# A change to a kernel

A Trainium2 kernel in raw Bass. Each change is traced through the code before it is run; then its result is given, and at the end why.

## The inputs

From the reference program:

~~~python
kernel_name = 'mk_seq_postln_d2_jaxref_r8_988a43'
~~~

The reference program's inputs, by name, type and shape:

~~~text
L0_attn_x: float32 [2, 1024, 256]
L0_attn_w_qkv: float32 [768, 256]
L0_attn_w_out: float32 [256, 256]
L0_attn_b_out: float32 [256]
L0_ffn_w_gate: int8 [256, 1024]
L0_ffn_w_up: int8 [256, 1024]
L0_ffn_w_down: int8 [1024, 256]
L0_ffn_s_gate: float32 [1024]
L0_ffn_s_up: float32 [1024]
L0_ffn_s_down: float32 [256]
L1_attn_wqkv: float32 [768, 256]
L1_attn_wg: float32 [256, 256]
L1_attn_wo: float32 [256, 256]
L1_attn_gn_weight: float32 [4]
L1_attn_gn_bias: float32 [4]
L1_ffn_gate_w: float32 [64, 256]
L1_ffn_experts_w1: float32 [64, 176, 256]
L1_ffn_experts_w2: float32 [64, 256, 176]
L1_ffn_shared_gate_up: float32 [704, 256]
L1_ffn_shared_down: float32 [256, 352]
~~~

## The kernel

This version passes the check below. Parts that the changes do not touch are left out, as marked.

~~~python
from contextlib import ExitStack
import concourse.bass as bass
from concourse import mybir
F32 = mybir.dt.float32
BF16 = mybir.dt.bfloat16
F16 = mybir.dt.float16
I8 = mybir.dt.int8
I32 = mybir.dt.int32
U32 = mybir.dt.uint32
ALU = mybir.AluOpType
ACT = mybir.ActivationFunctionType
AX = mybir.AxisListType
P = 128
BATCH, SEQ, E = 2, 1024, 256
TOK = BATCH * SEQ
KT = E // P
NT = TOK // P
CH = 512
NCH = TOK // CH
EPS = 1e-5
CREDIT = 1
H0, D0 = 16, 16
G0 = 4
GROUPS = BATCH * H0 // G0
KTS = SEQ // P
QC = SEQ // CH
PARTS = 3
PAIRS = ((0, 0), (0, 1), (1, 0), (1, 1), (0, 2), (2, 0))
STACK = len(PAIRS) * D0
ROWS = STACK + PARTS
SCALE0 = float(D0) ** -0.5
def scope(nc, ctx, tag):
    made = []
    def sb(name, shape, dt=F32):
        return ctx.enter_context(nc.sbuf_tensor(f"{tag}_{name}", shape, dt))
    def ps(name, shape=(P, CH), dt=F32):
        return ctx.enter_context(nc.psum_tensor(f"{tag}_{name}", list(shape), dt))
    def sem(name):
        made.append(nc.alloc_semaphore(f"{tag}_{name}"))
        return made[-1]
    def clear():
        if made:
            nc.clear_and_free_semaphores(made)
            nc.all_engine_barrier()
    ctx.callback(clear)
    return sb, ps, sem
def attend(nc, a, keep):
    with ExitStack() as ctx:
        sb, ps, sem = scope(nc, ctx, "attn")
        x, x_t, ident, ident_bf, o_tok = (keep[n] for n in ("x", "x_t", "ident", "ident_bf", "o_tok"))
        QT = CH // P
        QB = CH // 32
        NB = G0 * QT
        UNITS = GROUPS * QC
        STEPS = UNITS * KTS
        SCORES = UNITS * NB
        BUFS, BANKS, SLOTS = 3, 3, 6
        AHEAD = NB + 8
        LOADS = 2 * len(PAIRS)
        w_qk = sb("w_qk", [P, KT, 2 * E])
        w_v = sb("w_v", [P, KT, E])
        bias = sb("bias", [P, E])
        parts = sb("parts", [P, SLOTS, PARTS, CH], BF16)
        rest = sb("rest", [P, 2, CH])
        q_st = [sb(f"q_st{i}", [P, G0, SEQ], BF16) for i in range(BUFS)]
        k_st = [sb(f"k_st{i}", [P, G0, SEQ], BF16) for i in range(BUFS)]
        v_st = sb("v_st", [P, BATCH, KTS, H0, 2 * D0])
        probs = [sb(f"probs{i}", [P, G0, CH]) for i in range(2)]
        neg = [sb(f"neg{i}", [P, NB, KTS]) for i in range(2)]
        neg_rest = sb("neg_rest", [P, NB, KTS])
        neg_parts = sb("neg_parts", [P, NB, 32], BF16)
        neg_rows = [sb(f"neg_rows{i}", [P, CH], BF16) for i in range(2)]
        least = sb("least", [P, NB])
        gap = sb("gap", [P, NB, KTS])
# ... lines 75 to 81 stand in the diff
        st_ps = [ps(f"st{i}") for i in range(BANKS)]
        o_ps = ps("o")
        mx_ps = [ps(f"mx{i}", (P, 2 * CH)) for i in range(2)]
        loaded = [sem(f"loaded{c}") for c in range(NCH)]
        weights, v_weights, x_in, ready, biased = (sem(n) for n in (
            "weights", "v_weights", "x_in", "ready", "biased"))
        projected, high_done, rest_done, mid_done, low_done = (sem(n) for n in (
            "projected", "high_done", "rest_done", "mid_done", "low_done"))
        saved = [sem(f"saved{i}") for i in range(SLOTS)]
        v_done, v_kept = sem("v_done"), sem("v_kept")
        stack = [sem(f"stack{i}") for i in range(BUFS)]
        marked = sem("marked")
        scored, maxed = sem("scored"), sem("maxed")
        neg_chain, neg_split, neg_turned, neg_out = (sem(n) for n in (
            "neg_chain", "neg_split", "neg_turned", "neg_out"))
        neg_in = [sem(f"neg_in{i}") for i in range(2)]
        least_in, gap_in, wj_in = sem("least_in"), sem("gap_in"), sem("wj_in")
# ... lines 99 to 106 stand in the diff
        ring, slot = [], {}
        def claim(*what):
            slot[what] = len(ring)
            ring.append(what)
        def dealt(s):
            first = AHEAD + 2 * s
            return range(min(first, SCORES), min(first + 2, SCORES))
        for n in range(NB + 2):
            claim("score", n)
        claim("neg", 0)
        for n in range(NB + 2, AHEAD):
            claim("score", n)
        for s in range(STEPS):
            for n in dealt(s):
                claim("score", n)
            if s % KTS == 5 and s // KTS + 1 < UNITS:
                claim("neg", s // KTS + 1)
        block = ctx.enter_context(nc.Block())
        @block.sync
        def _(sp):
            def save(n):
                c, m = blocks[n]
                qk, half, b, cc = m // 2, m % 2, c // QC, c % QC
                sp.wait_ge(low_done, n + 1)
                for p in range(2):
                    sp.dma_start(a["parts"][2 * (2 * b + half) + p, qk, :, :, cc * CH:(cc + 1) * CH]
                                 .rearrange("a r t -> r a t"),
                                 parts[64 * p:64 * p + 64, n % SLOTS]).then_inc(saved[n % SLOTS], 16)
            def load_stack(g):
                for n in range(4 * (g // 2), 4 * (g // 2) + 4):
                    sp.wait_ge(saved[n % SLOTS], 32 * saves[n])
                if g >= BUFS:
                    sp.wait_ge(st_made, (g - BUFS + 1) * QC * KTS * G0)
                for j, (qp, kp) in enumerate(PAIRS):
                    rows = slice(D0 * j, D0 * j + D0)
                    sp.dma_start(k_st[g % BUFS][rows], a["parts"][g, 1, kp].rearrange("(h d) t -> d h t", d=D0)
                                 ).then_inc(stack[g % BUFS], 16)
                    sp.dma_start(q_st[g % BUFS][rows], a["parts"][g, 0, qp].rearrange("(h d) t -> d h t", d=D0)
                                 ).then_inc(stack[g % BUFS], 16)
            def place_neg(m):
                g, c = m // QC, m % QC
                sp.wait_ge(neg_out, m + 1)
                for h in range(G0):
                    sp.dma_start(q_st[g % BUFS][96:P, h, c * CH:(c + 1) * CH],
                                 neg_rows[m % 2][32 * h:32 * h + 32]).then_inc(neg_in[m % 2], 16)
            def place_wj(m):
                sp.wait_ge(wj_in, m + 1)
                sp.dma_start(a["wj"][m], wj[m % 2][:]).then_inc(wj_saved[m % 2], 16)
                sp.wait_ge(wj_saved[m % 2], 16 * (m // 2 + 1))
                if m >= 2:
                    sp.wait_ge(coef_in, m - 1)
                for h in range(G0):
                    sp.dma_start(wq[m % 2][32 * h:32 * h + 32].rearrange("r (t a) k -> r t a k", a=4),
                                 a["wj"][m].rearrange("(a r) (t h) k -> h r t a k", r=32, h=G0)[h]
                                 ).then_inc(wq_in[m % 2], 16)
            sp.dma_start(w_qk[:], a["w_qk"].rearrange("(k p) n -> p k n", p=P)).then_inc(weights, 16)
            for c in range(NCH):
                sp.dma_start(x_t[:, :, c * CH:(c + 1) * CH],
                             a["x_t"].rearrange("(k p) n -> p k n", p=P)[:, :, c * CH:(c + 1) * CH]
                             ).then_inc(loaded[c], 16)
            for n in range(len(blocks)):
                save(n)
                if n == 3:
                    load_stack(0)
                if n == 5:
                    load_stack(1)
                if n == 11:
                    load_stack(2)
            sp.wait_ge(ready, 10)
            for i in range(1, BUFS):
                sp.dma_start(k_st[i][STACK:P], k_st[0][STACK:P]).then_inc(marked, 16)
            sp.dma_start(x[:], a["x"].rearrange("(t p) n -> p t n", p=P)).then_inc(x_in, 16)
            sp.dma_start(bias[:], a["b_out"].partition_broadcast(P)).then_inc(x_in, 16)
            place_neg(0)
            place_wj(0)
            for m in range(1, UNITS):
                if m % QC == 1 and m >= 2 * QC - 1 and m // QC + BUFS - 1 < GROUPS:
                    load_stack(m // QC + BUFS - 1)
                place_neg(m)
                place_wj(m)
            for i in range(BUFS):
                sp.wait_ge(stack[i], 16 * LOADS * len(range(i, GROUPS, BUFS)))
        @block.gpsimd
        def _(pool):
            done = 0
            def ordered(instruction):
                nonlocal done
                instruction.then_inc(ready, 1)
                done += 1
                pool.wait_ge(ready, done)
            ordered(pool.memset(v_st[:], 1.0))
            for m in (ident_bf, ident):
                ordered(pool.memset(m[:], 0.0))
                ordered(pool.affine_select(out=m[:], in_=m[:], compare_op=ALU.not_equal, fill=1.0,
                                           base=0, pattern=[[-1, P]], channel_multiplier=1))
            ordered(pool.memset(neg_parts[:], 0.0))
            marks = k_st[0][STACK:P].rearrange("r h (j k) -> r h j k", k=P)
            ordered(pool.memset(marks, 0.0))
            for part in range(PARTS):
                ordered(pool.affine_select(out=marks, in_=marks, compare_op=ALU.not_equal, fill=1.0,
                                           base=-KTS * part, pattern=[[0, G0], [-1, KTS], [0, P]],
                                           channel_multiplier=1))
            ordered(pool.memset(keep["neg_half"][:], -0.5))
            def split_neg(m):
                now = neg[m % 2]
                part = [neg_parts[:, :, j * KTS:(j + 1) * KTS] for j in range(PARTS)]
                pool.wait_ge(maxed, m * NB + NB)
                if m:
                    pool.wait_ge(neg_turned, m)
                pool.tensor_copy(part[0], now[:]).then_inc(neg_chain, 1)
                pool.wait_ge(neg_chain, 3 * m + 1)
                pool.tensor_tensor(neg_rest[:], now[:], part[0], ALU.subtract).then_inc(neg_chain, 1)
                pool.wait_ge(neg_chain, 3 * m + 2)
                pool.tensor_copy(part[1], neg_rest[:]).then_inc(neg_chain, 1)
                pool.wait_ge(neg_chain, 3 * m + 3)
                pool.tensor_tensor(part[2], neg_rest[:], part[1], ALU.subtract).then_inc(neg_split, 1)
                pool.wait_ge(least_in, m + 1)
                if m:
                    pool.wait_ge(wj_in, m)
                pool.tensor_tensor(gap[:], least[:].unsqueeze(2).to_broadcast([P, NB, KTS]), now[:],
                                   ALU.subtract).then_inc(gap_in, 1)
# ... lines 228 to 236 stand in the diff
                pool.wait_ge(sum_chain, 3 * u + 1)
                pool.tensor_tensor(prod[:, 0:4], prod[:, 0:4], prod[:, 4:8], ALU.add).then_inc(sum_chain, 1)
# ... lines 239 to 255 stand in the diff
            def project(n):
                c, m = blocks[n]
                pe.wait_ge(loaded[c], 16)
                if n >= BANKS:
                    pe.wait_ge(rest_done, n - BANKS + 1)
                for k in range(KT):
                    mm = pe.matmul(st_ps[n % BANKS][:], w_qk[:, k, m * P:(m + 1) * P],
                                   x_t[:, k, c * CH:(c + 1) * CH], start=(k == 0), stop=(k == KT - 1))
                mm.then_inc(projected, 1)
            def project_v(t):
                n = len(blocks) + t
                if t < BANKS:
                    pe.wait_ge(rest_done, n - BANKS + 1)
                else:
                    pe.wait_ge(v_kept, t - BANKS + 1)
                for k in range(KT):
                    mm = pe.matmul(st_ps[n % BANKS][:, 0:E], x_t[:, k, t * P:(t + 1) * P], w_v[:, k, :],
                                   start=(k == 0), stop=(k == KT - 1))
                mm.then_inc(v_done, 1)
            def free_slot(r):
                if r >= 2:
                    kind, n = ring[r - 2]
                    pe.wait_ge(maxed if kind == "score" else neg_out, n + 1)
                return mx_ps[r % 2]
            def score(n):
                m, i = n // NB, n % NB
                g, c = m // QC, m % QC
                qt, h = i // G0, i % G0
                if i == 0 and c == 0:
                    pe.wait_ge(stack[g % BUFS], 16 * LOADS * (g // BUFS + 1))
                bank = free_slot(slot["score", n])
                q = q_st[g % BUFS][0:STACK, h, c * CH + qt * P:c * CH + (qt + 1) * P]
                for half in range(2):
                    mm = pe.matmul(bank[:, half * CH:(half + 1) * CH], q,
                                   k_st[g % BUFS][0:STACK, h, half * CH:(half + 1) * CH], start=True, stop=True)
                mm.then_inc(scored, 1)
            def turn_neg(m):
                bank = free_slot(slot["neg", m])
                pe.wait_ge(neg_split, m + 1)
                for qt in range(QT):
                    mm = pe.transpose(bank[:].bitcast(BF16)[:, qt * P:(qt + 1) * P],
                                      neg_parts[:, qt * G0:(qt + 1) * G0].rearrange("p h r -> p (h r)"), ident_bf[:])
                mm.then_inc(neg_turned, 1)
            def scores_t(s, h):
                u, kt = s // KTS, s % KTS
                g, c = u // QC, u % QC
                n = s * G0 + h
                if n >= BANKS:
                    pe.wait_ge(exp_done, n - BANKS + 1)
                pe.matmul(st_ps[n % BANKS][:], k_st[g % BUFS][:, h, kt * P:(kt + 1) * P],
                          q_st[g % BUFS][:, h, c * CH:(c + 1) * CH], start=True, stop=True).then_inc(st_made, 1)
            def pv(s):
                u, kt = s // KTS, s % KTS
                g = u // QC
                b, head = g // 4, G0 * (g % 4)
                if s:
                    pe.wait_ge(pv_kept, s)
                pe.wait_ge(exp_done, G0 * (s + 1))
                for h in range(G0):
                    mm = pe.matmul(o_ps[32 * h:32 * h + 32, :], v_st[:, b, kt, head + h], probs[s % 2][:, h],
                                   start=True, stop=True)
                mm.then_inc(pv_done, 1)
            pe.wait_ge(weights, 16)
            for n in range(len(blocks)):
                project(n)
            pe.wait_ge(v_weights, 16)
            for t in range(NT):
                project_v(t)
                score(t)
            pe.wait_ge(ready, 11)
            score(NB)
            score(NB + 1)
            turn_neg(0)
            for n in range(NB + 2, AHEAD):
                score(n)
            pe.wait_ge(v_kept, NT)
            pe.wait_ge(marked, 16 * (BUFS - 1))
            for s in range(STEPS):
                u, kt = s // KTS, s % KTS
                if kt == 0:
                    pe.wait_ge(neg_in[u % 2], 16 * G0 * (u // 2 + 1))
                deal = list(dealt(s))
                scores_t(s, 0)
                scores_t(s, 1)
                for n in deal[0:1]:
                    score(n)
                scores_t(s, 2)
                if s >= 1:
                    pv(s - 1)
                scores_t(s, 3)
                for n in deal[1:2]:
                    score(n)
                if kt == 5 and u + 1 < UNITS:
                    turn_neg(u + 1)
            pv(STEPS - 1)
        @block.scalar
        def _(act):
            act.dma_start(w_v[:], a["w_v"].rearrange("(k p) n -> p k n", p=P)).then_inc(v_weights, 16)
            for n in range(len(blocks)):
                act.wait_ge(projected, n + 1)
                if n >= SLOTS:
                    act.wait_ge(saved[n % SLOTS], 32 * saves[n - SLOTS])
                act.activation(parts[:, n % SLOTS, 0], st_ps[n % BANKS][:], ACT.Copy).then_inc(high_done, 1)
            act.wait_ge(ready, 1)
            for t in range(NT):
                act.wait_ge(v_done, t + 1)
                act.activation(v_st[:, t // KTS, t % KTS, :, 0:D0],
                               st_ps[(len(blocks) + t) % BANKS][:, 0:E].rearrange("p (h d) -> p h d", d=D0),
                               ACT.Copy).then_inc(v_kept, 1)
            def keep_neg(m):
                act.wait_ge(neg_turned, m + 1)
                if m >= 2:
                    act.wait_ge(neg_in[m % 2], 16 * G0 * (m // 2))
                act.activation(neg_rows[m % 2][:], mx_ps[slot["neg", m] % 2][:].bitcast(BF16)[:, 0:CH],
                               ACT.Copy).then_inc(neg_out, 1)
            def weigh(m):
                act.wait_ge(gap_in, m + 1)
                if m >= 2:
                    act.wait_ge(wj_saved[m % 2], 16 * (m // 2))
                act.activation(wj[m % 2][:], gap[:], ACT.Exp, scale=SCALE0).then_inc(wj_in, 1)
            keep_neg(0)
            weigh(0)
            for s in range(STEPS):
                u, kt = s // KTS, s % KTS
                if s >= 2:
                    act.wait_ge(pv_done, s - 1)
                for h in range(G0):
                    n = s * G0 + h
                    act.wait_ge(st_made, n + 1)
                    act.activation(probs[s % 2][:, h], st_ps[n % BANKS][:], ACT.Exp, scale=SCALE0).then_inc(exp_done, 1)
                    if kt == 6 and h == 0 and u + 1 < UNITS:
                        keep_neg(u + 1)
                if kt == 7 and u + 1 < UNITS:
                    weigh(u + 1)
        @block.vector
        def _(dve):
            for n in range(len(blocks)):
                dve.wait_ge(high_done, n + 1)
                dve.tensor_tensor(rest[:, n % 2], st_ps[n % BANKS][:], parts[:, n % SLOTS, 0],
                                  ALU.subtract).then_inc(rest_done, 1)
                dve.wait_ge(rest_done, n + 1)
                dve.tensor_copy(parts[:, n % SLOTS, 1], rest[:, n % 2]).then_inc(mid_done, 1)
                dve.wait_ge(mid_done, n + 1)
                dve.tensor_tensor(parts[:, n % SLOTS, 2], rest[:, n % 2], parts[:, n % SLOTS, 1],
                                  ALU.subtract).then_inc(low_done, 1)
            def reduce(n):
                m, i = n // NB, n % NB
                if i == 0 and m >= 2:
                    dve.wait_ge(gap_in, m - 1)
                dve.wait_ge(scored, n + 1)
                dve.tensor_reduce(neg[m % 2][:, i], mx_ps[slot["score", n] % 2][:].rearrange("p (j k) -> p j k", k=P),
                                  AX.X, ALU.max, negate=True).then_inc(maxed, 1)
            def find_least(m):
                dve.wait_ge(maxed, m * NB + NB)
                if m:
                    dve.wait_ge(gap_in, m)
                dve.tensor_reduce(least[:], neg[m % 2][:], AX.X, ALU.min).then_inc(least_in, 1)
            def turn_pv(s):
                u, kt = s // KTS, s % KTS
                if kt == 0 and u >= 2:
# ... lines 416 to 436 stand in the diff
            for n in range(NB, AHEAD):
                reduce(n)
            for s in range(STEPS):
                deal = list(dealt(s))
                for n in deal[0:1]:
                    reduce(n)
                if s % KTS == 4 and s // KTS + 1 < UNITS:
# ... lines 444 to 455 stand in the diff
TC = CH // P
HALVES = 2
X_SCALE = 1024.0
REST_SCALE = 16.0
def norm_parts(makers, keep, turn=True):
    sb, ps, sem = makers
    norm = dict(x=keep["x"], x_t=keep["x_t"], ident=keep["ident"], half=keep["neg_half"],
                turn_ps=[ps(f"turn{k}") for k in range(KT)] if turn else None,
                stats=sb("ln_stats", [P, NT, 6]), mv=sb("ln_mv", [P, NT, 2]),
                var=sb("ln_var", [P, NT]), rstd=sb("ln_rstd", [P, NT]))
    for name in ("summed", "stat", "aggr", "var_in", "rstd_in", "normed", "turned", "kept"):
        norm[name] = sem(name)
    return norm
def norm_add(dve, norm, t, y):
    x = norm["x"]
    return dve.tensor_tensor(x[:, t], y, x[:, t], ALU.add).then_inc(norm["summed"], 1)
def norm_measure(dve, norm, c):
    stats, mv = norm["stats"], norm["mv"]
    for t in range(c * TC, (c + 1) * TC):
        dve.wait_ge(norm["summed"], t + 1)
        dve.bn_stats(stats[:, t], norm["x"][:, t]).then_inc(norm["stat"], 1)
    for t in range(c * TC, (c + 1) * TC):
        dve.wait_ge(norm["stat"], t + 1)
        dve.bn_aggr(mv[:, t], stats[:, t]).then_inc(norm["aggr"], 1)
    dve.wait_ge(norm["aggr"], (c + 1) * TC)
    dve.tensor_scalar(norm["var"][:, c * TC:(c + 1) * TC], mv[:, c * TC:(c + 1) * TC, 1], EPS, None,
                      ALU.add).then_inc(norm["var_in"], 1)
def norm_root(pool, norm, c):
    pool.wait_ge(norm["var_in"], c + 1)
    pool.tensor_tensor(norm["rstd"][:, c * TC:(c + 1) * TC], norm["var"][:, c * TC:(c + 1) * TC],
                       norm["half"][:, 0:TC], ALU.pow).then_inc(norm["rstd_in"], 1)
def norm_scale(dve, norm, c):
    x, mv, rstd = norm["x"], norm["mv"], norm["rstd"]
    dve.wait_ge(norm["rstd_in"], c + 1)
    for t in range(c * TC, (c + 1) * TC):
        dve.tensor_scalar(x[:, t], x[:, t], mv[:, t, 0:1], rstd[:, t:t + 1],
                          ALU.subtract, ALU.mult).then_inc(norm["normed"], 1)
def norm_turn(pe, norm, c):
    if c:
        pe.wait_ge(norm["kept"], KT * c)
    for t in range(TC):
        pe.wait_ge(norm["normed"], c * TC + t + 1)
        for k in range(KT):
            mm = pe.transpose(norm["turn_ps"][k][:, t * P:(t + 1) * P],
                              norm["x"][:, c * TC + t, k * P:(k + 1) * P], norm["ident"][:])
    mm.then_inc(norm["turned"], 1)
def norm_keep(act, norm, c):
    act.wait_ge(norm["turned"], c + 1)
    for k in range(KT):
        act.activation(norm["x_t"][:, k, c * CH:(c + 1) * CH], norm["turn_ps"][k][:],
                       ACT.Copy).then_inc(norm["kept"], 1)
def project_out(nc, a, keep):
    with ExitStack() as ctx:
        sb, ps, sem = scope(nc, ctx, "out0")
        o_tok = keep["o_tok"]
        w = sb("w", [P, KT, E])
        o_t = [sb(f"o_t{i}", [P, KT, CH]) for i in range(2)]
        y_ps = [ps(f"y{i}") for i in range(2)]
        w_up, w_down, s_up, s_down = (keep[n] for n in ("w_up", "w_down", "s_up", "s_down"))
        raw_up = sb("raw_up", [P, 2, KT, INTER], I8)
        raw_down = sb("raw_down", [P, MT, E], I8)
        weights, o_turned, made = (sem(n) for n in ("weights", "o_turned", "made"))
        raw_in, scales, cast = (sem(n) for n in ("raw_in", "scales", "cast"))
        norm = norm_parts((sb, ps, sem), keep)
        block = ctx.enter_context(nc.Block())
        @block.sync
        def _(sp):
            sp.dma_start(w[:], a["w_out"].rearrange("(k p) n -> p k n", p=P)).then_inc(weights, 16)
            for j, name in enumerate(("w_gate", "w_up")):
                sp.dma_start(raw_up[:, j], a[name].bitcast(I8).rearrange("(k p) n -> p k n", p=P)).then_inc(raw_in, 16)
            sp.dma_start(raw_down[:], a["w_down"].bitcast(I8).rearrange("(k p) n -> p k n", p=P)).then_inc(raw_in, 16)
            for j, name in enumerate(("s_gate", "s_up")):
                sp.dma_start(s_up[:, j], a[name]).then_inc(scales, 16)
            sp.dma_start(s_down[:], a["s_down"].partition_broadcast(P)).then_inc(scales, 16)
            sp.wait_ge(scales, 48)
        @block.vector
        def _(dve):
            def turn(c):
                if c >= 2:
                    dve.wait_ge(made, (c - 1) * TC)
                for k in range(KT):
                    dve.transpose(o_t[c % 2][:, k],
                                  o_tok[:, KT * (c // QC) + k, c % QC * (CH // 32):(c % QC + 1) * (CH // 32)]
# ... lines 539 to 557 left out
        def _(pe):
            pe.wait_ge(weights, 16)
            for c in range(NCH + LAG):
                if c < NCH:
                    for t in range(c * TC, (c + 1) * TC):
                        pe.wait_ge(o_turned, KT * (c + 1))
                        if t >= 2:
                            pe.wait_ge(norm["summed"], t - 1)
# ... lines 566 to 581 left out
def quantised_ffn(nc, a, keep):
    with ExitStack() as ctx:
        sb, ps, sem = scope(nc, ctx, "ffn0")
# ... lines 585 to 648 left out
        def _(dve):
            def split_x(c):
# ... lines 651 to 653 left out
                dve.tensor_scalar(parts[:, 0], chunk, X_SCALE, None, ALU.mult).then_inc(split, 1)
                dve.wait_ge(split, HALVES * c + 1)
                dve.scalar_tensor_tensor(out=x_rest[:], in0=chunk, scalar=X_SCALE, in1=parts[:, 0],
                                         op0=ALU.mult, op1=ALU.subtract).then_inc(halved, 1)
                dve.wait_ge(halved, c + 1)
                dve.tensor_scalar(parts[:, 1], x_rest[:], REST_SCALE, None, ALU.mult).then_inc(split, 1)
            split_x(0)
            def close(c):
                for t in range(c * TC, (c + 1) * TC):
                    dve.wait_ge(made, t + 1)
                    if t >= 2:
                        dve.wait_ge(norm["summed"], t - 1)
                    dve.tensor_tensor(y_sb[t % 2][:], y_ps[t % 2][:, 0:E], s_down[:], ALU.mult).then_inc(scaled, 1)
# ... lines 667 to 670 left out
            for c in range(NCH + 1):
                if c < NCH:
                    for m in range(MT):
# ... lines 674 to 680 left out
                        dve.scalar_tensor_tensor(out=fused[c % 2][:, m], in0=u_ps[n % 2][:],
                                                 scalar=s_up[:, 1, m:m + 1], in1=gate[n % 2][:],
                                                 op0=ALU.mult, op1=ALU.mult).then_inc(fuse, 1)
# ... lines 684 to 705 left out
def retention(nc, a, keep):
    with ExitStack() as ctx:
        sb, ps, sem = scope(nc, ctx, "ret")
# ... lines 709 to 761 left out
        def _(pool):
# ... lines 763 to 774 left out
            for n, (c, side, m) in enumerate(rot):
                pool.wait_ge(cos_done, n + 1)
                pool.wait_ge(sin_done, n + 1)
                pool.tensor_tensor(qk_t[:, side, m, c * CH:(c + 1) * CH], part[:, n % 2], swapped[:, n % 2],
                                   ALU.add).then_inc(rot_done, 1)
            for n, (c, m) in enumerate(gates):
                pool.wait_ge(g_r, n + 1)
                pool.tensor_tensor(g_num[:, n % 2], g_num[:, n % 2], g_exp[:, n % 2], ALU.mult).then_inc(g_q, 1)
# ... lines 783 to 787 left out
        def _(pe):
# ... lines 789 to 831 left out
            for t in range(NT):
                n = t % KTS
                if t:
                    pe.wait_ge(state_in, t)
                for h in range(H1):
                    r, m = D1 * (h % 2), h // 2
                    mm = pe.matmul(banks[4 + m][r:r + D1, 0:D1], k_tok[:, t, h * D1:(h + 1) * D1],
                                   v[:, t, h * D1:(h + 1) * D1], start=(n == 0), stop=(n == KTS - 1),
# ... lines 840 to 863 left out
            for c in range(NCH + LAG):
                if c < NCH:
                    for t in range(c * TC, (c + 1) * TC):
                        b = t // KTS
                        pe.wait_ge(weighed, KT * (b + 1))
                        if t >= 2:
                            pe.wait_ge(norm["summed"], t - 1)
# ... lines 871 to 905 left out
        def _(dve):
            swap = [i ^ 1 for i in range(32)]
            for n, (c, side, m) in enumerate(rot):
# ... lines 909 to 913 left out
                dve.tensor_tensor(part[:, n % 2], banks[n % 2][:], tab[(n // 2) % 2][:, side, 0],
                                  ALU.mult).then_inc(cos_done, 1)
                dve.wait_ge(swap_done, n + 1)
                dve.tensor_tensor(swapped[:, n % 2], swapped[:, n % 2], tab[(n // 2) % 2][:, side, 1],
                                  ALU.mult).then_inc(sin_done, 1)
            def gate_parts(n):
# ... lines 920 to 926 left out
                dve.scalar_tensor_tensor(out=g_num[:, n % 2], in0=g_exp[:, n % 2], scalar=2.0, in1=g_exp[:, n % 2],
                                         op0=ALU.add, op1=ALU.mult).then_inc(g_n, 1)
                dve.wait_ge(g_n, n + 1)
                dve.tensor_scalar(g_exp[:, n % 2], g_num[:, n % 2], 2.0, None, ALU.add).then_inc(g_d, 1)
            def gate_inverse(n):
                dve.wait_ge(g_d, n + 1)
                dve.reciprocal(g_exp[:, n % 2], g_exp[:, n % 2]).then_inc(g_r, 1)
            def gate_close(n):
                c, m = gates[n]
                dve.wait_ge(g_q, n + 1)
                dve.tensor_tensor(mish[:, m, c * CH:(c + 1) * CH], mish[:, m, c * CH:(c + 1) * CH],
                                  g_num[:, n % 2], ALU.mult).then_inc(g_done, 1)
            dve.wait_ge(groot, 7)
            for t in range(NT):
# ... lines 941 to 943 left out
                for i in range(2):
                    dve.tensor_tensor(masked[t % 2][:, i], banks[i][:, 0:KT * P].rearrange("p (m t) -> p m t", m=KT),
                                      causal[:], ALU.mult).then_inc(mask_done, 1)
# ... lines 947 to 960 left out
            for b in range(BATCH):
                for m in range(KT):
                    i = b * KT + m
                    dve.wait_ge(ret_in, KTS * (b + 1))
# ... lines 965 to 973 left out
            dve.tensor_tensor(gtmp[:, 0], mean, mean, ALU.mult).then_inc(gsq, 1)
            dve.wait_ge(gsq, 1)
            dve.tensor_tensor(var, var, gtmp[:, 0], ALU.add).then_inc(gsq, 1)
# ... lines 977 to 980 left out
            dve.tensor_tensor(gtmp[:, 0], gtmp[:, 1], gtmp[:, 1], ALU.mult).then_inc(gsq, 1)
# ... lines 982 to 984 left out
            dve.tensor_scalar(gtmp[:, 2], gtmp[:, 2], 0.0, EPS, ALU.max, ALU.add).then_inc(gsq, 1)
            dve.wait_ge(gpow, 1)
            dve.wait_ge(consts, 32)
            for b in range(BATCH):
                dve.tensor_tensor(gtmp[:, 4, b * KT:(b + 1) * KT], gtmp[:, 3, b * KT:(b + 1) * KT], gn[:, 0],
                                  ALU.mult).then_inc(gsq, 1)
            dve.wait_ge(gsq, 8)
            dve.tensor_tensor(gtmp[:, 0], gtmp[:, 1], gtmp[:, 4], ALU.mult).then_inc(gsq, 1)
# ... lines 993 to 998 left out
            for b in range(BATCH):
                for m in range(KT):
                    i = b * KT + m
                    r = ret[:, m, b * SEQ:(b + 1) * SEQ]
                    dve.tensor_scalar(r, r, gtmp[:, 4, i:i + 1], gtmp[:, 5, i:i + 1], ALU.mult,
                                      ALU.add).then_inc(applied, 1)
                    dve.wait_ge(applied, i + 1)
                    dve.tensor_tensor(r, r, mish[:, m, b * SEQ:(b + 1) * SEQ], ALU.mult).then_inc(weighed, 1)
# ... lines 1007 to 1019 left out
def route(nc, a, keep):
    with ExitStack() as ctx:
        sb, ps, sem = scope(nc, ctx, "route")
# ... lines 1023 to 1037 left out
        before = sb("before", [P, P], BF16)
# ... lines 1039 to 1143 left out
        def _(dve):
# ... lines 1145 to 1160 left out
            chain(dve.tensor_tensor(expo[:], best[:, :, 0:TOP], best[:, :, 0:1].to_broadcast([P, NT, TOP]),
                                    ALU.subtract))
            dve.wait_ge(exp_in, 1)
            chain(dve.tensor_reduce(esum[:], expo[:], AX.X, ALU.add))
            chain(dve.reciprocal(esum[:], esum[:]))
            chain(dve.tensor_tensor(weight[:], expo[:], esum[:].unsqueeze(2).to_broadcast([P, NT, TOP]), ALU.mult))
            for k in range(TOP):
                op = dve.tensor_tensor(chosen[:, k], iota[:, 0:EXPERTS].unsqueeze(1).to_broadcast([P, NT, EXPERTS]),
                                       best_f[:, :, k:k + 1].to_broadcast([P, NT, EXPERTS]), ALU.is_equal)
            chain(op)
            chain(dve.tensor_copy(member[:], chosen[:, 0]))
            for k in range(1, TOP):
                chain(dve.tensor_tensor(member[:], member[:], chosen[:, k], ALU.add))
            for t in range(NT):
                chain(dve.tensor_tensor(sums[:, t + 1], sums[:, t], member[:, t], ALU.add))
            assert steps == A_VC
            dve.wait_ge(counted, 1)
            chain(dve.tensor_scalar(count_i[:, 0:1], m_ps[0:EXPERTS, 0:1], float(P - 1), None, ALU.add))
            chain(dve.tensor_single_scalar(count_i[:, 1:2], count_i[:, 0:1], 7, ALU.logical_shift_right))
            chain(dve.tensor_copy(n_tiles[:], count_i[:, 1:2].to_broadcast([EXPERTS, P])))
            dve.wait_ge(based, 1)
            chain(dve.tensor_scalar(base[:], m_ps[:, 0:EXPERTS], float(P), None, ALU.mult))
# ... lines 1183 to 1185 left out
            chain(dve.tensor_reduce(owner_f[:], past[:], AX.X, ALU.add))
# ... lines 1187 to 1189 left out
            for i in range(2):
                chain(dve.tensor_tensor(place[:, i * PER_BANK:(i + 1) * PER_BANK],
                                        l_ps[i][:].rearrange("p (t e) -> p t e", e=EXPERTS),
                                        base[:].unsqueeze(1).to_broadcast([P, PER_BANK, EXPERTS]), ALU.add))
            for k in range(TOP):
                chain(dve.tensor_tensor(pick[:], place[:], chosen[:, k], ALU.mult))
                chain(dve.tensor_reduce(slot[:, :, k], pick[:], AX.X, ALU.add))
# ... lines 1197 to 1202 left out
            for n, (t, k) in enumerate(pairs):
# ... lines 1204 to 1207 left out
                dve.tensor_scalar(hot_high[:, n % HOTS, 0], iota[:], high[:, t, k:k + 1], float(t),
                                  ALU.is_equal, ALU.mult)
                dve.tensor_scalar(hot_high[:, n % HOTS, 1], iota[:], high[:, t, k:k + 1], lane[:, 0:1],
                                  ALU.is_equal, ALU.mult).then_inc(hot_in, 1)
            dve.wait_ge(hot_used, len(pairs))
            chain(dve.tensor_scalar(tok_f[:], m_ps[:, 0:TILES], float(P), None, ALU.mult))
            chain(dve.tensor_tensor(tok_f[:], m_ps[:, TILES:2 * TILES], tok_f[:], ALU.add))
            chain(dve.tensor_copy(tok_i[:], tok_f[:]))
def experts(nc, a, keep):
    with ExitStack() as ctx:
        sb, ps, sem = scope(nc, ctx, "exp")
# ... lines 1219 to 1257 left out
        def _(pool):
            pool.sem_inc(stepped, CREDIT)
            with pool.Fori(0, TURNS) as i:
                steps = 0
                def held(semaphore, value):
# ... lines 1263 to 1265 left out
                    pool.tensor_tensor(spare[:], ident[:, 0:1], ident[:, 1:2], ALU.add).then_inc(stepped, 1)
# ... lines 1267 to 1277 left out
            pool.tensor_tensor(spare[:], ident[:, 0:1], ident[:, 1:2], ALU.add).then_inc(stepped, 1)
# ... lines 1279 to 1364 left out
def combine(nc, a, keep):
    with ExitStack() as ctx:
        sb, ps, sem = scope(nc, ctx, "comb")
# ... lines 1368 to 1407 left out
        def _(pe):
# ... lines 1409 to 1419 left out
            def shared_down(c):
                for t in range(c * TC, (c + 1) * TC):
                    if t >= 2:
                        pe.wait_ge(norm["summed"], t - 1)
# ... lines 1424 to 1443 left out
        def _(dve):
            def fuse_shared(c):
                for m, rows in enumerate(SH_TILES):
# ... lines 1447 to 1451 left out
                    dve.tensor_tensor(sh_h[c % 2][0:rows, m], u_ps[n % 2][0:rows, :], sh_gate[n % 2][0:rows],
                                      ALU.mult).then_inc(fuse, 1)
            def gather(c):
                for t in range(c * TC, (c + 1) * TC):
                    for k in range(TOP):
# ... lines 1457 to 1460 left out
                        dve.scalar_tensor_tensor(x[:, t], got[n % B][:], weight[:, t, k:k + 1], x[:, t],
                                                 ALU.mult, ALU.add).then_inc(added, 1)
# ... lines 1463 to 1476 left out
        sb, ps, sem = scope(nc, ctx, "moe")
# ... lines 1478 to 1482 left out
def program(nc, a, out, stages=9):
    with ExitStack() as ctx:
        sb, ps, sem = scope(nc, ctx, "keep")
        keep = dict(x=sb("x", [P, NT, E]), x_t=sb("x_t", [P, KT, TOK]), ident=sb("ident", [P, P]),
                    ident_bf=sb("ident_bf", [P, P], BF16), neg_half=sb("neg_half", [P, NT]))
        if stages >= 0:
            with ExitStack() as own:
                sb0 = scope(nc, own, "l0")[0]
                keep.update(o_tok=sb0("o_tok", [P, 2 * BATCH, SEQ // 32, 2 * D0]))
# ... lines 1492 to 1506 left out
        sb, ps, sem = scope(nc, ctx, "store")
# ... lines 1508 to 1515 left out
def lay_out(i):
# ... lines 1517 to 1523 left out
    w = t(np.asarray(i["L0_attn_w_out"])).reshape(KT, 2, G0, D0, E)
# ... lines 1525 to 1558 left out
def scratch(nc, a):
    a["parts"] = nc.dram_tensor("parts", (GROUPS, 2, PARTS, G0 * D0, SEQ), BF16, kind="Internal").ap()
    a["wj"] = nc.dram_tensor("wj", (GROUPS * QC, P, G0 * CH // P, KTS), F32, kind="Internal").ap()
# ... lines 1562 to 1564 left out
~~~

## The check

Each version is built for the chip and then run in the instruction-level simulator with its race detector on. The run must end, and the outputs must be finite and agree with the reference within bounds. A version can fail by a data race, a semaphore race, a deadlock, NaN or inf, wrong values, a read of memory that it has not written, or a refusal by the build. The simulator fills memory that was never written with NaN and refuses most reads of bytes that still belong to an earlier tile.

## Change 1, to the kernel above

~~~diff
--- before.py
+++ after.py
@@ -75,7 +75,7 @@
         wj = [sb(f"wj{i}", [P, NB, KTS]) for i in range(2)]
         wq = [sb(f"wq{i}", [P, QB, KTS]) for i in range(2)]
         coef = [sb(f"coef{i}", [P, QB, KTS]) for i in range(2)]
-        total = sb("total", [P, QB])
+        total = [sb(f"total{i}", [P, QB]) for i in range(2)]
         prod = sb("prod", [P, KTS, QB, D0])
         pv_t = [x_t[:].rearrange("p k n -> p (k n)").rearrange("p (k n d) -> p k n d", k=KTS, d=2 * D0),
                 sb("pv_t", [P, KTS, QB, 2 * D0])[:]]
@@ -99,8 +99,8 @@
         wj_saved = [sem(f"wj_saved{i}") for i in range(2)]
         wq_in = [sem(f"wq_in{i}") for i in range(2)]
         st_made, exp_done, pv_done, pv_kept = (sem(n) for n in ("st_made", "exp_done", "pv_done", "pv_kept"))
-        coef_chain, coef_in, sum_chain, combined = (sem(n) for n in (
-            "coef_chain", "coef_in", "sum_chain", "combined"))
+        coef_in, totalled, inverted, sum_chain, summed, combined = (sem(n) for n in (
+            "coef_in", "totalled", "inverted", "sum_chain", "summed", "combined"))
         blocks = [(2 * b + cc, 2 * side + half) for b in range(BATCH) for half in range(2)
                   for cc in range(QC) for side in range(2)]
         saves = {n: n // SLOTS + 1 for n in range(len(blocks))}
@@ -228,9 +228,9 @@
             def combine(u):
                 g, c = u // QC, u % QC
                 i, p = g // 2, g % 2
-                pool.wait_ge(coef_in, u + 1)
                 if u:
                     pool.wait_ge(combined, u)
+                pool.wait_ge(coef_in, u + 1)
                 pool.tensor_tensor(prod[:], pv_t[u % 2][:, :, :, 0:D0],
                                    coef[u % 2][:].rearrange("p n k -> p k n").unsqueeze(3)
                                    .to_broadcast([P, KTS, QB, D0]), ALU.mult).then_inc(sum_chain, 1)
@@ -239,17 +239,28 @@
                 pool.wait_ge(sum_chain, 3 * u + 2)
                 pool.tensor_tensor(prod[:, 0:2], prod[:, 0:2], prod[:, 2:4], ALU.add).then_inc(sum_chain, 1)
                 pool.wait_ge(sum_chain, 3 * u + 3)
-                pool.tensor_tensor(o_tok[:, i, c * QB:(c + 1) * QB, D0 * p:D0 * p + D0], prod[:, 0], prod[:, 1],
-                                   ALU.add).then_inc(combined, 1)
+                pool.tensor_tensor(prod[:, 0], prod[:, 0], prod[:, 1], ALU.add).then_inc(summed, 1)
+                pool.wait_ge(summed, u + 1)
+                pool.wait_ge(inverted, u + 1)
+                pool.tensor_tensor(o_tok[:, i, c * QB:(c + 1) * QB, D0 * p:D0 * p + D0], prod[:, 0],
+                                   total[u % 2][:].unsqueeze(2).to_broadcast([P, QB, D0]),
+                                   ALU.mult).then_inc(combined, 1)
+            def weigh_sums(u):
+                pool.wait_ge(pv_kept, (u + 1) * KTS)
+                pool.wait_ge(wq_in[u % 2], 16 * G0 * (u // 2 + 1))
+                pool.tensor_tensor(coef[u % 2][:], wq[u % 2][:], pv_t[u % 2][:, :, :, D0].rearrange("p k n -> p n k"),
+                                   ALU.mult).then_inc(coef_in, 1)
             split_neg(0)
             for u in range(UNITS):
                 if u + 1 < UNITS:
                     split_neg(u + 1)
                 if u >= 1:
+                    weigh_sums(u - 1)
                     combine(u - 1)
                 if u == 0:
                     pool.wait_ge(x_in, 32)
                 pool.tensor_tensor(x[:, u], x[:, u], bias[:], ALU.add).then_inc(biased, 1)
+            weigh_sums(UNITS - 1)
             combine(UNITS - 1)
         @block.tensor
         def _(pe):
@@ -416,21 +427,13 @@
                     dve.wait_ge(combined, u - 1)
                 dve.wait_ge(pv_done, s + 1)
                 dve.transpose(pv_t[u % 2][:, kt].rearrange("p n d -> p (n d)"), o_ps[:]).then_inc(pv_kept, 1)
-            def coefficients(u):
-                now = coef[u % 2]
-                dve.wait_ge(pv_kept, (u + 1) * KTS)
-                dve.wait_ge(wq_in[u % 2], 16 * G0 * (u // 2 + 1))
+            def invert_total(u):
+                dve.wait_ge(coef_in, u + 1)
                 if u >= 2:
                     dve.wait_ge(combined, u - 1)
-                dve.tensor_tensor(now[:], wq[u % 2][:], pv_t[u % 2][:, :, :, D0].rearrange("p k n -> p n k"),
-                                  ALU.mult).then_inc(coef_chain, 1)
-                dve.wait_ge(coef_chain, 3 * u + 1)
-                dve.tensor_reduce(total[:], now[:], AX.X, ALU.add).then_inc(coef_chain, 1)
-                dve.wait_ge(coef_chain, 3 * u + 2)
-                dve.reciprocal(total[:], total[:]).then_inc(coef_chain, 1)
-                dve.wait_ge(coef_chain, 3 * u + 3)
-                dve.tensor_tensor(now[:], now[:], total[:].unsqueeze(2).to_broadcast([P, QB, KTS]),
-                                  ALU.mult).then_inc(coef_in, 1)
+                dve.tensor_reduce(total[u % 2][:], coef[u % 2][:], AX.X, ALU.add).then_inc(totalled, 1)
+                dve.wait_ge(totalled, u + 1)
+                dve.reciprocal(total[u % 2][:], total[u % 2][:]).then_inc(inverted, 1)
             for n in range(NB):
                 reduce(n)
             find_least(0)
@@ -444,12 +447,12 @@
                     find_least(s // KTS + 1)
                 if s >= 1:
                     turn_pv(s - 1)
-                if s >= KTS and s % KTS == 1:
-                    coefficients(s // KTS - 1)
+                if s >= KTS and s % KTS == 3:
+                    invert_total(s // KTS - 1)
                 for n in deal[1:2]:
                     reduce(n)
             turn_pv(STEPS - 1)
-            coefficients(UNITS - 1)
+            invert_total(UNITS - 1)
 INTER = 1024
 MT = INTER // P
 LAG = 1
~~~

### Trace

1. The hunks, in order.
 - Allocation: `total` changes from one [P, QB] buffer to two, indexed by `u % 2`.
 - Semaphores: `coef_chain` goes; `totalled`, `inverted` and `summed` arrive; `coef_in` stays.
 - `combine(u)`: the `combined` wait moves ahead of the `coef_in` wait. The last add now goes to `prod[:, 0]`, and a new multiply by `total[u % 2]` writes `o_tok`.
 - New `weigh_sums(u)` on Pool writes `coef[u % 2]` and increments `coef_in`. Calls are added in the Pool loop and after it.
 - On Vector, `coefficients(u)` is replaced by `invert_total(u)`: a reduce and a reciprocal on `total[u % 2]`.
 - The Vector call site moves from `s % KTS == 1` to `s % KTS == 3`, and the tail call is replaced.

2. Constants. `KTS` = 1024/128 = 8, `QT` = 512/128 = 4, `NB` = 4·4 = 16, `GROUPS` = 8, `QC` = 2, `UNITS` = 16, `STEPS` = 128, `SCORES` = 256, `AHEAD` = 24, `QB` = 16. `total` grows by 16·4 = 64 bytes per partition, and there are two more semaphores, so no space sum is needed.

3. Operands of the new instructions. `weigh_sums` multiplies `wq[u % 2]` [P, 16, 8] by `pv_t[u % 2][:, :, :, D0]`, rearranged to [P, 16, 8], into `coef` of that shape. `wq`, `pv_t` and `coef` are all SBUF: `pv_t` is either the `x_t` view or an `sb` buffer. The Trainium skill's GPSIMD page bars that engine from PSUM only, and no PSUM operand appears. The final multiply takes `prod[:, 0]` [P, 16, 16] and `total` broadcast to [P, QB, D0] = [P, 16, 16]. The shapes agree.

4. Is `total` written before `combine(u)` reads it? `invert_total(u)` reduces into `total[u % 2]`, waits `totalled >= u + 1`, takes the reciprocal and increments `inverted`. `combine(u)` waits `inverted, u + 1`. On reuse, `invert_total(2)` waits `combined, 1`, so `combine(0)` has finished with slot 0. That pair is ordered.

5. Is `coef` overwritten while Vector still reads it? `weigh_sums(2)` writes slot 0. Pool has by then passed `combine(0)`, which waited `inverted, 1`, so the reduce over slot 0 was finished. `combine(1)` waited `combined, 1`, after every read in `combine(0)`. The old slot is free. The Pool chain on `prod` also has its waits: `sum_chain` up to 3u + 3, then `summed, u + 1`, before the multiply reads `prod[:, 0]`.

6. What does the increment of `coef_in` mean to Sync? `place_wj(m)` waits `coef_in, m - 1` before refilling `wq[m % 2]`. For m = 2 that is 1, reached once `weigh_sums(0)` has read `wq[0]`. The protection of `wq` holds, with the signal now coming from Pool.

7. `coef_in` used to be raised by Vector from its own program position. Now Vector waits for it: `dve.wait_ge(coef_in, u + 1)`. Where does Pool reach the matching increment? Pool's order is:
 - `split_neg(0)`
 - trip u = 0: `split_neg(1)`, then the bias add on `x[:, 0]`
 - trip u = 1: `split_neg(2)`, then `weigh_sums(0)`, then `combine(0)`
 - trip u = 2: `split_neg(3)`, then `weigh_sums(1)`.
 So `weigh_sums(u)` sits behind `split_neg(u + 2)` for every u up to 13.

8. What does `split_neg(2)` need? `pool.wait_ge(maxed, m * NB + NB)` with m = 2 gives 48. `maxed` is raised only by `reduce(n)`, once each, so 48 needs `reduce(0)` to `reduce(47)` all complete.

9. Where does Vector issue `reduce(47)`? Before the step loop it runs n = 0..15 and then `range(NB, AHEAD)` = 16..23. In the loop, `dealt(s)` is 24 + 2s and 25 + 2s. Step 0 gives 24, 25; step 3 gives 30, 31; step 10 gives 44, 45; step 11 gives 46, 47. Thus 47 is `deal[1]` of step 11.

10. Where does Vector issue `invert_total(0)`? The condition `s >= KTS and s % KTS == 3` first holds at s = 11, with argument 11 // 8 − 1 = 0. Inside the step the printed order is `deal[0:1]` (reduce 46), the step-4 branch (not taken), `turn_pv(10)`, `invert_total(0)`, and only then `deal[1:2]` (reduce 47).

11. Do the waits form a cycle? Vector at s = 11 has finished `reduce(46)`, so `maxed` stands at 47. Vector waits `coef_in >= 1`. Only `weigh_sums(0)` on Pool increments `coef_in`, and Pool stands in `split_neg(2)` at `maxed >= 48`. The missing increment is `reduce(47)`, which Vector issues after the wait where it stands. Each queue holds the other's next increment, so neither moves.

12. Could another line supply either increment? `coef_in` has one `then_inc` after the diff, and the old one in `coefficients` is removed. `maxed` has only the one in `reduce`. PE can still score 47, but that raises `scored`, not `maxed`. The cycle therefore does not depend on timing.

13. Does the run get as far as s = 11? `split_neg(1)` needs `maxed` 32, met by `reduce(31)` at step 3, which is `deal[1]` with no `invert_total` ahead of it because s < 8. `find_least(1)` at step 4 waits `gap_in, 1`, given by `split_neg(0)`. `reduce(32)` at step 4 also waits `gap_in` 1. `turn_neg(1)` at step 5 and `keep_neg(1)` at step 6 feed `neg_in[1]` for step 8. None of these waits on `coef_in`. The removed `coefficients(0)` ran at step 9 and waited on `pv_kept`, which Vector's own earlier turns raise, and on `wq_in`, which Sync's loads raise, never on `split_neg(2)`. That is why the earlier version had no such loop.

14. A middle trip confirms the pattern. For u = 6, `invert_total(6)` is at s = 8·7 + 3 = 59. `weigh_sums(6)` stands behind `split_neg(8)`, which needs `maxed` 144, hence `reduce(143)`, and 25 + 2·59 = 143 is again `deal[1]` of the same step. At the end, u = 15 has no `split_neg` in front of it and would not be held this way, but the first trip never lets the run get that far.

15. Weighing. The buffers `total`, `coef`, `wq`, `pv_t` and `prod` are ordered by waits and the operands are legal, so no race or refusal stands ahead of the cycle in the printed lines. The circular wait at step 11 between Vector (`coef_in` 1) and Pool (`maxed` 48) is certain on every schedule. The forecast is a deadlock in the attention phase, before any output is written.

Verdict before the run: it deadlocks (chance of passing: 2 in 100).

### Result

The version deadlocked.

~~~text
DeadlockException: Deadlock detected!
simulate(): machine quiescent with 26 timeline(s) still parked — deadlock:
  core 0 I-1382: parked on SemWait { wait: SyncWait { sync_type: semaphore, id: 127, ant_name: Some("attn_maxed"), wait_mode: sem_ge_imm, wait_value: Some(48), wait_reg: None }, receive_overhead_ns: 29 }
  core 0 I-183: parked on SemWait { wait: SyncWait { sync_type: semaphore, id: 131, ant_name: Some("attn_neg_out"), wait_mode: sem_ge_imm, wait_value: Some(3), wait_reg: None }, receive_overhead_ns: 0 }
  core 0 I-3925: parked on SemWait { wait: SyncWait { sync_type: semaphore, id: 141, ant_name: Some("attn_st_made"), wait_mode: sem_ge_imm, wait_value: Some(53), wait_reg: None }, receive_overhead_ns: 8 }
[cut]
~~~

## Trying a fix

Step 11 found it: attn_maxed parked at 48 is Pool's split_neg(2), held while Vector waits coef_in 1. The same call then needs least_in 3 from find_least(2) at s = 12, so moving past reduce(47) alone is insufficient; invert_total must follow find_least. The message is cut.

~~~diff
--- before.py
+++ after.py
@@ -448,5 +448,5 @@
                 if s >= 1:
                     turn_pv(s - 1)
-                if s >= KTS and s % KTS == 3:
+                if s >= KTS and s % KTS == 4:
                     invert_total(s // KTS - 1)
                 for n in deal[1:2]:
~~~

At s = 12 Vector has issued reduce(47) and find_least(2), so split_neg(2) can finish and weigh_sums(0) can raise coef_in. The first dependent turn needing combined 1 is turn_pv(16), issued at s = 17, after the inversion. The offsets repeat every eight steps and the tail call is unchanged. No space or count changes. The remaining risk is a race in the moved work that the deadlock hid. Chance of passing: 91 in 100.

The patched version passed the check.

The run confirms that the cycle is gone in the simulator; the patched version was not run on a chip. This cures the fault and keeps the change, giving up one step of room between inversion and `turn_pv`. "attn_maxed parked at 48 is Pool's" is unproven: `score(49)` waits for the same count, likely as I-1382. "invert_total must follow find_least" holds only while `weigh_sums` stays behind `split_neg`; calling it earlier is another place.

## Why change 1 failed

The rule comes from the code: a queue runs in order, so an increment issued behind a blocked wait never happens. Before change 1, `coefficients` raised `coef_in` from Vector's own queue, with no wait on Pool's `split_neg(u + 2)`. These are real semaphore waits, so a chip would hang too; the Trainium skill's page on hangs names unsatisfiable waits as a cause (not run).

The trace in hindsight. The trace's forecast of a deadlock was right, and steps 8 to 11 decided it. The message bears out that `maxed` stops short of 48. Its `attn_st_made` 53 also fits step 13's claim that the run reaches step 11, because the tensor queue goes on to `score(49)` in step 12 and stops there after 52 increments. The trace stopped at `maxed` and did not follow `split_neg(2)` to its later wait on `least_in` 3, which decides how far `invert_total` has to move. The patched version passed, so in the simulator no race or wrong value over `total`, `coef` and `wq`, the subject of steps 4 to 6, lay behind the deadlock.

To carry over. When work that raises a semaphore moves from one engine's queue to another's, list every wait ahead of it in the new queue, and check that none needs, directly or through other queues, an increment which the waiting engine issues only after its own wait.
